# A change to a kernel

A Trainium2 kernel in raw Bass. Each change is traced through the code before it is run; then its result is given, and at the end why.

## The inputs

From the reference program:

~~~python
kernel_name = 'mk_adj_resnorm_d4_adj_r2_f11c4b'
~~~

The reference program's inputs, by name, type and shape:

~~~text
x: float32 [8, 1024, 64]
adj: float32 [8, 1024, 1024]
nodemask: float32 [8, 1024]
L0_gnn_t: float32 []
L0_gnn_W1: float32 [128, 64]
L0_gnn_b1: float32 [64]
L0_gnn_W2: float32 [64, 64]
L0_gnn_b2: float32 [64]
L0_gnn_E1: float32 [128, 64]
L0_gnn_be1: float32 [64]
L0_gnn_E2: float32 [64, 1]
L0_gnn_be2: float32 [1]
L1_gnn_weight: float32 [64, 64]
L1_gnn_bias: float32 [64]
L2_gnn_W_embed: float32 [64, 128]
L2_gnn_Wl: float32 [3, 128, 128]
L2_gnn_bl: float32 [3, 128]
L2_gnn_W_proj: float32 [128, 64]
L2_gnn_b_proj: float32 [64]
L3_gnn_W0: float32 [64, 128]
L3_gnn_b0: float32 [128]
L3_gnn_W1: float32 [128, 128]
L3_gnn_b1: float32 [128]
L3_gnn_W2: float32 [128, 128]
L3_gnn_b2: float32 [128]
L3_gnn_Wout: float32 [128, 64]
L3_gnn_bout: float32 [64]
~~~

## The kernel

This version passes the check below.

~~~python
from contextlib import ExitStack
import numpy as np
import concourse.bass as bass
from concourse import mybir
P = 128
B, N, D, HID = 8, 1024, 64, 128
CH = N // P
HALF = N // 2
HC = CH // 2
PAIRS = B // 2
SLOTS = CH // 2
EPS = 1e-5
F32 = mybir.dt.float32
F32R = mybir.dt.float32r
ALU = mybir.AluOpType
ACT = mybir.ActivationFunctionType
AX_X = mybir.AxisListType.X
EXACT = ["ones"]
SPLIT = ["w1b", "dec0"]
WIDE = ["enc1", "enc2", "dec1", "dec2", "w1a"]
NARROW = ["w2", "gcn", "proj", "dout"]
N_EXACT = len(EXACT) * P
N_SPLIT = N_EXACT + len(SPLIT) * P
N_WHOLE = len(WIDE) * P + len(NARROW) * D
HI_COL = {n: i * P for i, n in enumerate(EXACT + SPLIT + ["enc0"])}
WHOLE_COL = {n: i * P for i, n in enumerate(WIDE)}
WHOLE_COL |= {n: len(WIDE) * P + i * D for i, n in enumerate(NARROW)}
EMBED, ENC0, N_STAGE = N_SPLIT, N_SPLIT + P, N_SPLIT + 2 * P
BCOL = {"enc1": 0, "enc2": 128, "dec1": 256, "dec2": 384, "w2": 512, "gcn": 576, "proj": 640, "dout": 704,
        "tanh": 768, "enc0": 769, "dec0": 770}
N_BIAS = 771
DENSE_AT = {(k, s): (5, 22) for k in range(8) for s in range(2)}
DENSE_AT |= {(0, 0): (8, 18), (0, 1): (8, 15), (7, 1): (10, 10), (1, 0): (5, 16), (1, 1): (5, 16)}
X_TERM_AT = (28, None)
LN_OF = {0: 0, 1: 1, 4: 2, 7: 3}
LIFT_OF = {2: 0, 5: 1}
MSG_OF = {2: 0, 3: 1, 5: 2, 6: 3}
LIFT_W = {2: "enc0", 5: "dec0"}
MSG_W = {2: "enc1", 3: "enc2", 5: "dec1", 6: "dec2"}
NODE_W = {1: "gcn", 4: "proj", 7: "dout"}
NARROW_K = (0, 1, 2, 5)
ORDER = [(k, s) for k in range(8) for s in range(2)]
FILLS = [(k, s) for k in (0, 1, 2, 5) for s in range(2)]
def graph_networks(nc: bass.Bass, x, x_feat, adj_t, mask, weights, whole, biases, out):
    with ExitStack() as ctx:
        def sb(name, shape, dt=F32):
            return ctx.enter_context(nc.sbuf_tensor(name, shape, dt))
        def sem(name):
            return ctx.enter_context(nc.semaphore(name))
        def sems(name, n):
            return [sem(f"{name}{i}") for i in range(n)]
        a_hi = [sb(f"a_hi{s}", [P, CH, N], F32R) for s in range(2)]
        a_lo = [sb(f"a_lo{s}", [P, CH, N], F32R) for s in range(2)]
        raw = sb("raw", [P, CH, N])
        stat = [sb(f"stat{s}", [P, CH, 2 * HID], F32R) for s in range(2)]
        feat_hi = sb("feat_hi", [P, N], F32R)
        feat_lo = sb("feat_lo", [P, N], F32R)
        rows = [sb(f"rows{s}", [P, N]) for s in range(2)]
        work = [sb(f"work{s}", [P, N]) for s in range(2)]
        xn = [sb(f"xn{s}", [P, CH, D]) for s in range(2)]
        x_in = sb("x_in", [P, CH, D])
        spare = sb("spare", [P, CH, D])
        xt = [sb(f"xt{s}", [P, HALF]) for s in range(2)]
        mk = [sb(f"mk{s}", [P, CH]) for s in range(2)]
        w_hi = sb("w_hi", [P, N_SPLIT + P], F32R)
        w_lo = sb("w_lo", [P, N_SPLIT + P - N_EXACT], F32R)
        w_whole = sb("w_whole", [P, N_WHOLE])
        bias = sb("bias", [P, N_BIAS])
        ln_s = [sb(f"ln_s{s}", [P, CH]) for s in range(2)]
        ln_q = [sb(f"ln_q{s}", [P, CH]) for s in range(2)]
        ln_d = [sb(f"ln_d{s}", [P, CH]) for s in range(2)]
        idle = sb("idle", [P, 1])
        ln_r = [sb(f"ln_r{s}", [P, CH]) for s in range(2)]
        eps = sb("eps", [P, 1])
        eps_set = sem("eps_set")
        table_loaded = sem("table_loaded")
        stage_w = raw[:, CH - 2:CH, :].rearrange("p c n -> p (c n)")
        y = [work[s][:, 0:HALF].rearrange("p (c d) -> p c d", d=D) for s in range(2)]
        sq = [work[s][:, HALF:N].rearrange("p (c d) -> p c d", d=D) for s in range(2)]
        agg = [ctx.enter_context(nc.psum_tensor(f"agg{s}", [P, N], F32)) for s in range(2)]
        den = [ctx.enter_context(nc.psum_tensor(f"den{s}", [P, N], F32)) for s in range(2)]
        w_loaded = sem("w_loaded")
        w_rounded = sem("w_rounded")
        w_product = sem("w_product")
        w_ready = sem("w_ready")
        whole_loaded = sem("whole_loaded")
        bias_loaded = sem("bias_loaded")
        x_loaded = sem("x_loaded")
        mask_loaded = sems("mask_loaded", 2)
        raw_loaded = sems("raw_loaded", SLOTS)
        out_stored = sem("out_stored")
        a_freed = sems("a_freed", 2)
        a_hi_ready = sems("a_hi_ready", SLOTS)
        a_lo_ready = sems("a_lo_ready", SLOTS)
        rows_added = sem("rows_added")
        bias_masked = sem("bias_masked")
        xb_ready = sems("xb_ready", 2)
        agg_done = sems("agg_done", 2)
        pre_done = sems("pre_done", 2)
        node_done = sems("node_done", 2)
        rows_done = sems("rows_done", 2)
        lift_done = sems("lift_done", 2)
        msg_done = sems("msg_done", 2)
        xt_loaded = sems("xt_loaded", 2)
        work_ready = sems("work_ready", 2)
        feat_hi_ready = sem("feat_hi_ready")
        feat_lo_ready = sem("feat_lo_ready")
        rows_ready = sems("rows_ready", 2)
        lifted = sems("lifted", 2)
        msg_biased = sems("msg_biased", 2)
        stat_hi_ready = sems("stat_hi_ready", 2)
        stat_ready = sems("stat_ready", 2)
        y_masked = sem("y_masked")
        y_done = sems("y_done", 2)
        ln_sum = sems("ln_sum", 2)
        ln_centered = sems("ln_centered", 2)
        ln_squared = sems("ln_squared", 2)
        ln_sqsum = sems("ln_sqsum", 2)
        ln_std = sems("ln_std", 2)
        ln_rstd = sems("ln_rstd", 2)
        ln_scaled = sems("ln_scaled", 2)
        def begins(u):
            return isinstance(u, int) and u == 0
        def batch(s, u):
            return u * 2 + s
        def n_agg(k, h, u):
            return u * 16 + (2 * k + h + 1)
        def n_stat(k, h, u):
            return u * 16 + (2 * k + h + 1)
        def n_residual(k, u):
            return u * 4 + (LN_OF[k] + 1)
        def n_node(k, h, u):
            return u * 8 + (2 * LN_OF[k] + h + 1)
        def n_work(k, h, u):
            return u * 16 + (2 * k + h + 1)
        def n_half(h, u):
            return u * 2 + (h + 1)
        def n_lift(k, h, u):
            return u * 4 + (2 * LIFT_OF[k] + h + 1)
        def n_msg(k, h, u):
            return u * 8 + (2 * MSG_OF[k] + h + 1)
        def n_fill(k, s, h, u):
            return u * (2 * len(FILLS)) + (2 * FILLS.index((k, s)) + h + 1)
        def cols(h):
            return slice(h * HALF, (h + 1) * HALF)
        def per_node(a, h=None):
            if h is None:
                return a.unsqueeze(2).to_broadcast([P, CH, D])
            return a[:, h * HC:(h + 1) * HC].unsqueeze(2).to_broadcast([P, HC, D])
        def per_feature(name):
            return bias[:, BCOL[name]:BCOL[name] + D].unsqueeze(1).to_broadcast([P, CH, D])
        def stat_hi(s, k, h):
            return stat[s][:, h * HC:(h + 1) * HC, 0:D if k in NARROW_K else HID]
        def stat_lo(s, k, h):
            w = D if k in NARROW_K else HID
            return stat[s][:, h * HC:(h + 1) * HC, w:2 * w]
        def chunks(h):
            return slice(h * HC, (h + 1) * HC)
        def half_of(a, h):
            return a[:, h * HC:(h + 1) * HC, :]
        def node_form(a, h):
            return a[:, cols(h)].rearrange("p (c n) -> p c n", n=HID)
        def first_x(s, u):
            return xn[1] if s == 1 and begins(u) else x_in
        block = ctx.enter_context(nc.Block())
        @block.sync
        def _(sp):
            def load_raw(s, u, first=None, slots=range(SLOTS)):
                b = batch(s, u)
                if first is None and slots[0] == 0:
                    sp.wait_ge(a_lo_ready[0], b)
                for j in first or slots:
                    if first is None:
                        sp.wait_ge(rows_added, (b - 1) * (CH - 1) + (2 * j + 1))
                        if j > 0:
                            sp.wait_ge(a_lo_ready[j], b)
                    sp.dma_start(raw[:, 2 * j:2 * j + 2, :], adj_t[b, :, 2 * j:2 * j + 2, :]).then_inc(raw_loaded[j], 16)
            def load_x(s, u, last_s=None, last_u=None):
                if last_s is not None:
                    sp.wait_ge(xb_ready[last_s], last_u * 4 + 1)
                    sp.wait_ge(stat_ready[last_s], n_stat(0, 1, last_u))
                sp.dma_start(first_x(s, u)[:], x[batch(s, u)]).then_inc(x_loaded, 16)
            def load_x_features(s, u):
                if not begins(u):
                    sp.wait_ge(pre_done[s], n_half(1, u - 1))
                sp.dma_start(xt[s][:], x_feat[batch(s, u)]).then_inc(xt_loaded[s], 16)
            def load_mask(s, u):
                if not begins(u):
                    sp.wait_ge(out_stored, (batch(s, u) - 1) * 16)
                sp.dma_start(mk[s][:], mask[batch(s, u)]).then_inc(mask_loaded[s], 16)
            def store(s, u):
                sp.wait_ge(ln_scaled[s], n_node(7, 1, u))
                sp.dma_start(out[batch(s, u)], spare[:]).then_inc(out_stored, 16)
            load_x(0, 0)
            load_raw(0, 0, first=range(0, 1))
            sp.dma_start(stage_w[:, 0:N_STAGE], weights).then_inc(w_loaded, 16)
            load_raw(0, 0, first=range(1, SLOTS - 1))
            sp.wait_ge(w_ready, 1)
            load_raw(0, 0, first=range(SLOTS - 1, SLOTS))
            load_x(1, 0)
            load_x_features(0, 0)
            load_raw(1, 0, slots=range(0, 1))
            sp.dma_start(bias[:], biases).then_inc(bias_loaded, 16)
            sp.dma_start(w_whole[:], whole).then_inc(whole_loaded, 16)
            load_raw(1, 0, slots=range(1, SLOTS))
            load_x_features(1, 0)
            load_mask(0, 0)
            load_mask(1, 0)
            def pair(u, more):
                if more:
                    load_raw(0, u + 1)
                    load_x(0, u + 1, 1, u)
                    load_x_features(0, u + 1)
                    load_raw(1, u + 1, slots=range(0, 2))
                store(0, u)
                if more:
                    load_x(1, u + 1, 0, u + 1)
                    load_x_features(1, u + 1)
                    load_raw(1, u + 1, slots=range(2, SLOTS))
                    load_mask(0, u + 1)
                store(1, u)
                if more:
                    load_mask(1, u + 1)
            with sp.Fori(0, PAIRS - 1) as u:
                pair(u, True)
            pair(PAIRS - 1, False)
            sp.wait_ge(out_stored, 16 * B)
        @block.gpsimd
        def _(pool):
            def add_rows(s, u, j):
                b = batch(s, u)
                pool.wait_ge(raw_loaded[j], (b + 1) * 16)
                at = b * (CH - 1) + 2 * j
                if j == 0:
                    if not begins(u):
                        pool.wait_ge(lifted[s], u * 4)
                    nc.gpsimd.tensor_tensor(rows[s][:], raw[:, 0], raw[:, 1], ALU.add).then_inc(rows_added, 1)
                    return
                for c in range(2):
                    pool.wait_ge(rows_added, at - 1 + c)
                    nc.gpsimd.tensor_tensor(rows[s][:], rows[s][:], raw[:, 2 * j + c], ALU.add).then_inc(rows_added, 1)
            def residual0(s, u):
                if begins(u):
                    pool.wait_ge(bias_loaded, 16)
                pool.wait_ge(x_loaded, (batch(s, u) + 1) * 16)
                if not begins(u):
                    pool.wait_ge(y_done[s], u * 8)
                elif s == 1:
                    pool.wait_ge(stat_ready[1], n_stat(0, 1, 0))
                nc.gpsimd.tensor_tensor(xn[s][:], first_x(s, u)[:], per_feature("w2"), ALU.add).then_inc(xb_ready[s], 1)
            def take_batch(s, u):
                j = SLOTS - 1
                if s == 0:
                    for i in range(SLOTS):
                        add_rows(s, u, i)
                if not begins(u):
                    pool.wait_ge(a_hi_ready[j], batch(s, u) + 1)
                    nc.gpsimd.tensor_tensor(a_lo[s][:, 2 * j:2 * j + 2], raw[:, 2 * j:2 * j + 2],
                                            a_hi[s][:, 2 * j:2 * j + 2].bitcast(F32), ALU.subtract).then_inc(a_lo_ready[j], 1)
                residual0(s, u)
                if s == 1:
                    for i in range(SLOTS):
                        add_rows(s, u, i)
            def residual(s, u, k):
                if k > 0:
                    n = u * 4 + (2 * (LN_OF[k] - 1) + s + 1)
                    for r in range(2):
                        pool.wait_ge(mask_loaded[r], (u + 1) * 16)
                    pool.wait_ge(xb_ready[1 - s], n_residual(k, u) + s)
                    nc.gpsimd.tensor_tensor(spare[:], per_node(mk[s][:]), per_feature("proj" if k == 1 else "dout"),
                                            ALU.mult).then_inc(bias_masked, 1)
                    pool.wait_ge(bias_masked, n)
                pool.wait_ge(stat_ready[s], n_stat(k + 1, 1, u))
                term = per_feature("gcn") if k == 0 else spare[:]
                nc.gpsimd.tensor_tensor(xn[s][:], xn[s][:], term, ALU.add).then_inc(xb_ready[s], 1)
            take_batch(0, 0)
            take_batch(1, 0)
            def pair(u, more):
                for k in (0, 1, 4):
                    for s in range(2):
                        residual(s, u, k)
                if more:
                    for s in range(2):
                        take_batch(s, u + 1)
            with pool.Fori(0, PAIRS - 1) as u:
                pair(u, True)
            pair(PAIRS - 1, False)
        @block.scalar
        def _(act):
            def split_adj(s, u, freed, slots=range(SLOTS)):
                b = batch(s, u)
                for j in slots:
                    act.wait_ge(raw_loaded[j], (b + 1) * 16)
                    if freed is not None:
                        if j < SLOTS - 1:
                            act.wait_ge(a_freed[s], freed * (SLOTS - 1) + (j + 1))
                        else:
                            act.wait_ge(agg_done[s], n_agg(7, 1, freed))
                    nc.scalar.activation(a_hi[s][:, 2 * j:2 * j + 2], raw[:, 2 * j:2 * j + 2], ACT.Copy).then_inc(a_hi_ready[j], 1)
            def round_x(s, u, last):
                act.wait_ge(x_loaded, (batch(s, u) + 1) * 16)
                if last is not None:
                    act.wait_ge(agg_done[s], n_agg(7, 1, last))
                for h in range(2):
                    nc.scalar.activation(stat_hi(s, 0, h), half_of(first_x(s, u), h), ACT.Copy).then_inc(stat_hi_ready[s], 1)
            def fill(k, s, u):
                for h in range(2):
                    if k == 0 and s == 0:
                        if not begins(u):
                            act.wait_ge(lift_done[1], (u - 1) * 4 + (2 * LIFT_OF[5] + h + 1))
                    elif k == 0:
                        act.wait_ge(pre_done[0], n_half(h, u))
                    elif k == 1 and s == 0:
                        act.wait_ge(pre_done[1], n_half(h, u))
                    elif k == 1:
                        act.wait_ge(rows_done[0], n_half(h, u))
                    elif k == 2 and s == 0:
                        act.wait_ge(rows_done[1], n_half(h, u))
                    elif s == 1:
                        act.wait_ge(lift_done[0], n_lift(k, h, u))
                    else:
                        act.wait_ge(lift_done[1], n_lift(2, h, u))
                    if k == 1:
                        act.wait_ge(rows_added, (batch(s, u) + 1) * (CH - 1))
                        source = rows[s]
                    else:
                        act.wait_ge(agg_done[s], n_agg(k, h, u))
                        source = agg[s]
                    nc.scalar.activation(feat_hi[:, cols(h)], source[:, cols(h)], ACT.Copy).then_inc(feat_hi_ready, 1)
            def take_aggregate(k, s, u):
                for h in range(2):
                    act.wait_ge(agg_done[s], n_agg(k, h, u))
                    nc.scalar.activation(work[s][:, cols(h)], agg[s][:, cols(h)],
                                         ACT.Copy if k == 1 else ACT.Relu).then_inc(work_ready[s], 1)
            def load_table(fn, loads):
                act.wait_ge(table_loaded, loads)
                nc.scalar.activation(idle[:], eps[:], fn).then_inc(table_loaded, 1)
            def norm_squares(k, s, u):
                for h in range(2):
                    act.wait_ge(ln_centered[s], n_node(k, h, u))
                    nc.scalar.activation(half_of(sq[s], h), half_of(y[s], h), ACT.Square).then_inc(ln_squared[s], 1)
            def norm_scale(k, s, u):
                for h in range(2):
                    act.wait_ge(ln_sqsum[s], n_node(k, h, u))
                    c = slice(h * HC, (h + 1) * HC)
                    nc.scalar.activation(ln_d[s][:, c], ln_q[s][:, c], ACT.Sqrt, bias=eps[:, 0:1], scale=1.0 / D).then_inc(ln_std[s], 1)
                if k < 7:
                    for h in range(2):
                        act.wait_ge(ln_scaled[s], n_node(k, h, u))
                        nc.scalar.activation(stat_hi(s, k + 1, h), half_of(xn[s], h), ACT.Copy).then_inc(stat_hi_ready[s], 1)
            def norm(k, s, u):
                norm_squares(k, s, u)
                norm_scale(k, s, u)
            def finish(k, s, u):
                if k == 0:
                    load_table(ACT.Tanh, u * 4 + (2 * s + 1))
                    for h in range(2):
                        act.wait_ge(pre_done[s], n_half(h, u))
                        nc.scalar.activation(work[s][:, cols(h)], den[s][:, cols(h)], ACT.Tanh,
                                             bias=bias[:, BCOL["tanh"]:BCOL["tanh"] + 1]).then_inc(work_ready[s], 1)
                    load_table(ACT.Sqrt, u * 4 + (2 * s + 2))
                elif k in LIFT_OF:
                    fill(k, s, u)
                    for h in range(2):
                        act.wait_ge(lifted[s], n_lift(k, h, u))
                        nc.scalar.activation(work[s][:, cols(h)], work[s][:, cols(h)], ACT.Relu).then_inc(work_ready[s], 1)
                else:
                    take_aggregate(k, s, u)
                if k == 1:
                    fill(k, s, u)
                if k in MSG_OF:
                    for h in range(2):
                        act.wait_ge(msg_biased[s], n_msg(k, h, u))
                        nc.scalar.activation(stat_hi(s, k + 1, h), node_form(work[s], h), ACT.Copy).then_inc(stat_hi_ready[s], 1)
            def take_rows(s, u):
                for h in range(2):
                    act.wait_ge(rows_done[s], n_half(h, u))
                    nc.scalar.activation(rows[s][:, cols(h)], agg[s][:, cols(h)], ACT.Copy).then_inc(rows_ready[s], 1)
            act.wait_ge(eps_set, 1)
            nc.scalar.activation(idle[:], eps[:], ACT.Tanh).then_inc(table_loaded, 1)
            round_x(0, 0, None)
            split_adj(0, 0, None)
            round_x(1, 0, None)
            split_adj(1, 0, None, range(0, 1))
            fill(0, 0, 0)
            split_adj(1, 0, None, range(1, 2))
            act.wait_ge(bias_loaded, 16)
            finish(0, 0, 0)
            split_adj(1, 0, None, range(2, SLOTS))
            norm(0, 0, 0)
            def pair(u, more):
                fill(0, 1, u)
                finish(0, 1, u)
                norm(0, 1, u)
                for k, s in ORDER[2:-2]:
                    finish(k, s, u)
                    if k in LN_OF:
                        norm(k, s, u)
                    if k == 1:
                        take_rows(s, u)
                finish(7, 0, u)
                if more:
                    split_adj(0, u + 1, u)
                    round_x(0, u + 1, u)
                norm(7, 0, u)
                finish(7, 1, u)
                if more:
                    split_adj(1, u + 1, u, range(0, 1))
                    round_x(1, u + 1, u)
                    split_adj(1, u + 1, u, range(1, 2))
                    fill(0, 0, u + 1)
                    split_adj(1, u + 1, u, range(2, SLOTS))
                    finish(0, 0, u + 1)
                    norm_squares(7, 1, u)
                    norm(0, 0, u + 1)
                    norm_scale(7, 1, u)
                else:
                    norm(7, 1, u)
            with act.Fori(0, PAIRS - 1) as u:
                pair(u, True)
            pair(PAIRS - 1, False)
        @block.vector
        def _(dve):
            def split_adj(s, u, slots=range(SLOTS - 1)):
                b = batch(s, u)
                for j in slots:
                    dve.wait_ge(a_hi_ready[j], b + 1)
                    nc.vector.tensor_tensor(a_lo[s][:, 2 * j:2 * j + 2], raw[:, 2 * j:2 * j + 2],
                                            a_hi[s][:, 2 * j:2 * j + 2].bitcast(F32), ALU.subtract).then_inc(a_lo_ready[j], 1)
            def split_stat(s, u, k, source):
                for h in range(2):
                    dve.wait_ge(stat_hi_ready[s], n_stat(k, h, u))
                    nc.vector.tensor_tensor(stat_lo(s, k, h), source(h), stat_hi(s, k, h).bitcast(F32),
                                            ALU.subtract).then_inc(stat_ready[s], 1)
            def fill(k, s, u):
                for h in range(2):
                    dve.wait_ge(feat_hi_ready, n_fill(k, s, h, u))
                    nc.vector.tensor_tensor(feat_lo[:, cols(h)], (rows if k == 1 else agg)[s][:, cols(h)],
                                            feat_hi[:, cols(h)].bitcast(F32), ALU.subtract).then_inc(feat_lo_ready, 1)
            def add_row_bias(k, s, u):
                b = BCOL[LIFT_W[k]]
                for h in range(2):
                    if k == 2:
                        dve.wait_ge(rows_ready[s], n_half(h, u))
                    dve.wait_ge(lift_done[s], n_lift(k, h, u))
                    nc.vector.scalar_tensor_tensor(out=work[s][:, cols(h)], in0=rows[s][:, cols(h)], scalar=bias[:, b:b + 1],
                                                   in1=den[s][:, cols(h)], op0=ALU.mult, op1=ALU.add).then_inc(lifted[s], 1)
            def add_msg_bias(k, s, u):
                source = agg[s] if k in LIFT_OF else den[s]
                b = BCOL[MSG_W[k]]
                b_all = bias[:, b:b + HID].unsqueeze(1).to_broadcast([P, HC, HID])
                for h in range(2):
                    dve.wait_ge(msg_done[s], n_msg(k, h, u))
                    nc.vector.tensor_tensor(node_form(work[s], h), node_form(source, h), b_all, ALU.add).then_inc(msg_biased[s], 1)
                split_stat(s, u, k + 1, lambda h: node_form(work[s], h))
            def norm_source(k, s):
                return [(agg if k == 0 else den)[s][:, h * HALF:h * HALF + HC * D].rearrange("p (c d) -> p c d", d=D) for h in range(2)]
            def mask_source(k, s, u):
                source = norm_source(k, s)
                dve.wait_ge(mask_loaded[s], (u + 1) * 16)
                for h in range(2):
                    dve.wait_ge(node_done[s], n_node(k, h, u))
                    nc.vector.tensor_tensor(half_of(y[s], h), source[h], per_node(mk[s], h), ALU.mult).then_inc(y_masked, 1)
            def norm_center(k, s, u):
                source = norm_source(k, s)
                dve.wait_ge(xb_ready[s], n_residual(k, u))
                for h in range(2):
                    if k >= 4:
                        dve.wait_ge(y_masked, u * 8 + (4 * (LN_OF[k] - 2) + 2 * s + h + 2))
                        nc.vector.tensor_tensor(half_of(y[s], h), half_of(y[s], h), half_of(xn[s], h), ALU.add).then_inc(y_done[s], 1)
                    else:
                        dve.wait_ge(node_done[s], n_node(k, h, u))
                        nc.vector.tensor_tensor(half_of(y[s], h), source[h], half_of(xn[s], h), ALU.add).then_inc(y_done[s], 1)
                for h in range(2):
                    dve.wait_ge(y_done[s], n_node(k, h, u))
                    nc.vector.tensor_reduce(ln_s[s][:, chunks(h)], half_of(y[s], h), AX_X, ALU.add).then_inc(ln_sum[s], 1)
                for h in range(2):
                    dve.wait_ge(ln_sum[s], n_node(k, h, u))
                    nc.vector.scalar_tensor_tensor(out=half_of(y[s], h), in0=per_node(ln_s[s], h), scalar=-1.0 / D, in1=half_of(y[s], h),
                                                   op0=ALU.mult, op1=ALU.add).then_inc(ln_centered[s], 1)
            def norm_scale(k, s, u):
                for h in range(2):
                    dve.wait_ge(ln_squared[s], n_node(k, h, u))
                    nc.vector.tensor_reduce(ln_q[s][:, chunks(h)], half_of(sq[s], h), AX_X, ALU.add).then_inc(ln_sqsum[s], 1)
                if k == 7:
                    if s == 0:
                        dve.wait_ge(mask_loaded[1], (u + 1) * 16)
                    else:
                        dve.wait_ge(out_stored, batch(0, u) * 16 + 16)
                    for r in range(2):
                        dve.wait_ge(xb_ready[r], n_residual(7, u))
                for h in range(2):
                    dve.wait_ge(ln_std[s], n_node(k, h, u))
                    nc.vector.reciprocal(ln_r[s][:, chunks(h)], ln_d[s][:, chunks(h)]).then_inc(ln_rstd[s], 1)
                for h in range(2):
                    dve.wait_ge(ln_rstd[s], n_node(k, h, u))
                    nc.vector.tensor_tensor(half_of(spare if k == 7 else xn[s], h), half_of(y[s], h), per_node(ln_r[s], h),
                                            ALU.mult).then_inc(ln_scaled[s], 1)
                if k < 7:
                    split_stat(s, u, k + 1, lambda h: half_of(xn[s], h))
            def norm(k, s, u):
                if k >= 4:
                    mask_source(k, s, u)
                norm_center(k, s, u)
                norm_scale(k, s, u)
            def finish(k, s, u):
                if k in (1, 2, 5):
                    fill(k, s, u)
                if k in LIFT_OF:
                    add_row_bias(k, s, u)
                if k in MSG_OF:
                    add_msg_bias(k, s, u)
                if k in LN_OF:
                    norm(k, s, u)
            nc.vector.memset(eps[:], EPS).then_inc(eps_set, 1)
            nc.vector.memset(ln_s[0][:], 0.0).then_inc(y_masked, 1)
            dve.wait_ge(x_loaded, 16)
            split_stat(0, 0, 0, lambda h: half_of(first_x(0, 0), h))
            dve.wait_ge(w_loaded, 16)
            nc.vector.tensor_copy(w_hi[:, 0:N_SPLIT], stage_w[:, 0:N_SPLIT]).then_inc(w_rounded, 1)
            dve.wait_ge(w_rounded, 1)
            nc.vector.tensor_tensor(w_lo[:, 0:N_SPLIT - N_EXACT], stage_w[:, N_EXACT:N_SPLIT],
                                    w_hi[:, N_EXACT:N_SPLIT].bitcast(F32), ALU.subtract)
            dve.wait_ge(w_product, 1)
            nc.vector.tensor_copy(w_hi[:, N_SPLIT:N_SPLIT + P], den[1][:, 0:P]).then_inc(w_rounded, 1)
            dve.wait_ge(w_rounded, 2)
            nc.vector.tensor_tensor(w_lo[:, N_SPLIT - N_EXACT:], den[1][:, 0:P], w_hi[:, N_SPLIT:N_SPLIT + P].bitcast(F32),
                                    ALU.subtract).then_inc(w_ready, 1)
            split_adj(0, 0, range(SLOTS))
            dve.wait_ge(x_loaded, 32)
            split_stat(1, 0, 0, lambda h: half_of(first_x(1, 0), h))
            split_adj(1, 0, range(0, 1))
            fill(0, 0, 0)
            split_adj(1, 0, range(1, SLOTS))
            norm(0, 0, 0)
            def pair(u, more):
                fill(0, 1, u)
                norm(0, 1, u)
                for k, s in ORDER[2:-2]:
                    finish(k, s, u)
                if more:
                    split_adj(0, u + 1)
                    split_stat(0, u + 1, 0, lambda h: half_of(x_in, h))
                norm(7, 0, u)
                if more:
                    split_adj(1, u + 1, range(0, 1))
                    split_stat(1, u + 1, 0, lambda h: half_of(x_in, h))
                    split_adj(1, u + 1, range(1, 2))
                    fill(0, 0, u + 1)
                    mask_source(7, 1, u)
                    split_adj(1, u + 1, range(2, SLOTS - 1))
                    norm_center(7, 1, u)
                    norm(0, 0, u + 1)
                    norm_scale(7, 1, u)
                else:
                    norm(7, 1, u)
            with dve.Fori(0, PAIRS - 1) as u:
                pair(u, True)
            pair(PAIRS - 1, False)
        @block.tensor
        def _(pe):
            def w(part, name):
                at = HI_COL[name] - (N_EXACT if part is w_lo else 0)
                return part[:, at:at + P]
            def feature_layer(target, terms, h, start=True, stop=True):
                for i, (wt, src) in enumerate(terms):
                    ins = nc.tensor.matmul(target[:, cols(h)], wt, src[:, cols(h)],
                                           start=(start and i == 0), stop=(stop and i == len(terms) - 1))
                return ins
            def split_terms(name):
                return [(w(w_hi, name), feat_hi), (w(w_hi, name), feat_lo), (w(w_lo, name), feat_hi)]
            def node_layer(target, s, name, width, h):
                at = WHOLE_COL[name]
                for i in range(HC):
                    c, out_at = h * HC + i, h * HALF + i * width
                    ins = nc.tensor.matmul(target[:, out_at:out_at + width], work[s][:, c * P:(c + 1) * P],
                                           w_whole[:, at:at + width], start=True, stop=True)
                return ins
            def first_dense(k, s, u):
                for h in range(2):
                    if k == 0:
                        pe.wait_ge(feat_lo_ready, n_fill(k, s, h, u))
                        feature_layer(den[s], split_terms("w1b"), h, start=False).then_inc(pre_done[s], 1)
                    elif k in LIFT_OF:
                        pe.wait_ge(feat_lo_ready, n_fill(k, s, h, u))
                        feature_layer(den[s], split_terms(LIFT_W[k]), h).then_inc(lift_done[s], 1)
                    elif k in MSG_OF:
                        pe.wait_ge(work_ready[s], n_work(k, h, u))
                        node_layer(den[s], s, MSG_W[k], HID, h).then_inc(msg_done[s], 1)
                    else:
                        pe.wait_ge(work_ready[s], n_work(k, h, u))
                        node_layer(den[s], s, NODE_W[k], D, h).then_inc(node_done[s], 1)
            def second_dense(k, s, u):
                for h in range(2):
                    if k == 0:
                        pe.wait_ge(work_ready[s], n_work(k, h, u))
                        node_layer(agg[s], s, "w2", D, h).then_inc(node_done[s], 1)
                    elif k == 1:
                        pe.wait_ge(feat_lo_ready, n_fill(k, s, h, u))
                        feature_layer(agg[s], [(w(w_hi, "ones"), feat_hi), (w(w_hi, "ones"), feat_lo)], h).then_inc(rows_done[s], 1)
                    elif k in LIFT_OF:
                        pe.wait_ge(work_ready[s], n_work(k, h, u))
                        node_layer(agg[s], s, MSG_W[k], HID, h).then_inc(msg_done[s], 1)
            def x_term(s, u):
                pe.wait_ge(xt_loaded[s], (u + 1) * 16)
                if s == 1:
                    pe.wait_ge(y_masked, u * 8 + 1)
                elif not begins(u):
                    pe.wait_ge(y_masked, u * 8 - 1)
                at = WHOLE_COL["w1a"]
                for h in range(2):
                    on = slice(h * D, (h + 1) * D)
                    nc.tensor.matmul(den[s][:, cols(h)], w_whole[on, at:at + P], xt[s][on, :], start=True, stop=False)
            def aggregate(k, s, u, start, stop):
                if k in NARROW_K:
                    terms = [(a_hi, slice(0, P)), (a_lo, slice(0, P))]
                else:
                    terms = [(a_hi, slice(0, P)), (a_hi, slice(P, 2 * P)), (a_lo, slice(0, P))]
                last = len(terms) - 1
                if k == 0:
                    steps = [(c, i, h) for c in range(CH) for i in range(len(terms)) for h in range(2)]
                else:
                    steps = [(c, i, h) for h in range(2) for c in range(CH) for i in range(len(terms))]
                for n, (c, i, h) in list(enumerate(steps))[start:stop]:
                    if n == 0 or (c == HC and i == 0 and h == 0):
                        pe.wait_ge(stat_ready[s], n_stat(k, c // HC, u))
                    if k == 2 and c == 0 and i == 0:
                        pe.wait_ge(rows_ready[s], n_half(h, u))
                    if k == 0 and c % 2 == 0 and i == 0 and h == 0:
                        pe.wait_ge(a_lo_ready[c // 2], batch(s, u) + 1)
                    src, at = terms[i]
                    ins = nc.tensor.matmul(agg[s][:, cols(h)], stat[s][:, c, at], src[s][:, c, cols(h)],
                                           start=(c == 0 and i == 0), stop=(c == CH - 1 and i == last))
                    if c == CH - 1 and i == last:
                        ins.then_inc(agg_done[s], 1)
                    elif k == 7 and h == 1 and c % 2 == 1 and i == last:
                        ins.then_inc(a_freed[s], 1)
            def stage(k, s, u, k0, s0, u0):
                first, second = DENSE_AT[k0, s0]
                aggregate(k, s, u, 0, first)
                first_dense(k0, s0, u0)
                if k == 0:
                    aggregate(k, s, u, first, second)
                    second_dense(k0, s0, u0)
                    aggregate(k, s, u, second, X_TERM_AT[s])
                    x_term(s, u)
                    if X_TERM_AT[s]:
                        aggregate(k, s, u, X_TERM_AT[s], None)
                else:
                    aggregate(k, s, u, first, second)
                    second_dense(k0, s0, u0)
                    aggregate(k, s, u, second, None)
            pe.wait_ge(w_loaded, 16)
            nc.tensor.matmul(den[1][:, 0:P], stage_w[:, EMBED:EMBED + P], stage_w[:, ENC0:ENC0 + P],
                             start=True, stop=True).then_inc(w_product, 1)
            pe.wait_ge(w_ready, 1)
            aggregate(0, 0, 0, 0, None)
            pe.wait_ge(whole_loaded, 16)
            x_term(0, 0)
            def pair(u, more):
                for (k0, s0), (k, s) in zip(ORDER, ORDER[1:]):
                    stage(k, s, u, k0, s0, u)
                if more:
                    stage(0, 0, u + 1, 7, 1, u)
                else:
                    first_dense(7, 1, u)
            with pe.Fori(0, PAIRS - 1) as u:
                pair(u, True)
            pair(PAIRS - 1, False)
def kernel(**inputs):
    import concourse.bacc as bacc
    from concourse.bass_utils import run_bass_kernel_spmd
    a = {k: np.asarray(v) for k, v in inputs.items()}
    def nodes(v):
        return np.ascontiguousarray(v.reshape(B, CH, P, -1).transpose(0, 2, 1, 3))
    def twice(v):
        return np.concatenate([v, v], axis=0)
    w1 = a["L0_gnn_W1"]
    parts = {
        "ones": np.ones((P, P), np.float32),
        "w1b": np.tile(w1[D:], (2, 2)), "w1a": np.tile(w1[:D], (2, 2)),
        "enc1": a["L2_gnn_Wl"][1], "enc2": a["L2_gnn_Wl"][2],
        "dec0": twice(a["L3_gnn_W0"]), "dec1": a["L3_gnn_W1"], "dec2": a["L3_gnn_W2"],
        "w2": np.concatenate([a["L0_gnn_W2"], np.zeros_like(a["L0_gnn_W2"])]), "gcn": twice(a["L1_gnn_weight"]),
        "proj": a["L2_gnn_W_proj"], "dout": a["L3_gnn_Wout"],
    }
    embed = a["L2_gnn_W_embed"].T
    weights = np.concatenate([parts[n] for n in EXACT + SPLIT] + [embed, embed, a["L2_gnn_Wl"][0]], axis=1)
    whole = np.concatenate([parts[n] for n in WIDE + NARROW], axis=1)
    along = [a["L2_gnn_bl"][1], a["L2_gnn_bl"][2], a["L3_gnn_b1"], a["L3_gnn_b2"],
             a["L0_gnn_b2"], a["L1_gnn_bias"], a["L2_gnn_b_proj"], a["L3_gnn_bout"]]
    down = [np.tile(a["L0_gnn_b1"], 2), a["L2_gnn_bl"][0], a["L3_gnn_b0"]]
    biases = np.concatenate([np.tile(np.concatenate(along), (P, 1)), np.stack(down, axis=1)], axis=1)
    arrays = {
        "x": nodes(a["x"]),
        "x_feat": np.ascontiguousarray(a["x"].reshape(B, 2, HALF, D).transpose(0, 1, 3, 2).reshape(B, P, HALF)),
        "adj_t": nodes(a["adj"].transpose(0, 2, 1)),
        "mask": np.ascontiguousarray(a["nodemask"].reshape(B, CH, P).transpose(0, 2, 1)),
        "weights": np.ascontiguousarray(weights),
        "whole": np.ascontiguousarray(whole),
        "biases": np.ascontiguousarray(biases),
    }
    nc = bacc.Bacc("TRN2", target_bir_lowering=False, num_devices=1, dynamic_dma_scratch_size=1024)
    aps = {n: nc.dram_tensor(n, v.shape, mybir.dt.from_np(v.dtype), kind="ExternalInput").ap() for n, v in arrays.items()}
    out = nc.dram_tensor("out", (B, P, CH, D), F32, kind="ExternalOutput").ap()
    graph_networks(nc, aps["x"], aps["x_feat"], aps["adj_t"], aps["mask"], aps["weights"], aps["whole"], aps["biases"], out)
    r = run_bass_kernel_spmd(nc, [arrays], core_ids=[0])
    return np.ascontiguousarray(r.results[0]["out"].transpose(0, 2, 1, 3)).reshape(B, N, D)
~~~

## The check

Each version is built for the chip and then run in the instruction-level simulator with its race detector on. The run must end, and the outputs must be finite and agree with the reference within bounds. A version can fail by a data race, a semaphore race, a deadlock, NaN or inf, wrong values, a read of memory that it has not written, or a refusal by the build. The simulator fills memory that was never written with NaN and refuses most reads of bytes that still belong to an earlier tile. The race detector takes semaphore waits and drains, with what follows from them, as order. Queue order serves between TensorE's matmuls and transposes, except in the row-tile case below; on another engine it does not order a compute instruction's write after an earlier compute instruction's read, whatever the distance. It also counts as data races, when nothing orders them, two engines on one PSUM bank and 32-partition quadrant, reads included; two matmuls from different row tiles of one tiling mode into one bank and quadrant; and two Pool instructions in which different Q7 cores both read or both write the same 16 partitions, the cores being counted from each operand's start partition. A wait on an engine's compute instruction covers its earlier compute instructions. Most reads of SBUF or PSUM bytes last written under another tensor's name are refused, padding included.

## Change 1, to the kernel above

~~~diff
--- before.py
+++ after.py
@@ -17,18 +17,19 @@
 AX_X = mybir.AxisListType.X
 EXACT = ["ones"]
 SPLIT = ["w1b", "dec0"]
-WIDE = ["enc1", "enc2", "dec1", "dec2", "w1a"]
+WIDE = ["w1a", "enc1", "enc2", "dec1", "dec2"]
 NARROW = ["w2", "gcn", "proj", "dout"]
 N_EXACT = len(EXACT) * P
 N_SPLIT = N_EXACT + len(SPLIT) * P
 N_WHOLE = len(WIDE) * P + len(NARROW) * D
 HI_COL = {n: i * P for i, n in enumerate(EXACT + SPLIT + ["enc0"])}
-WHOLE_COL = {n: i * P for i, n in enumerate(WIDE)}
-WHOLE_COL |= {n: len(WIDE) * P + i * D for i, n in enumerate(NARROW)}
+WHOLE = ["w1a", "w2", "gcn", "proj", "dout", "enc1", "enc2", "dec1", "dec2"]
+WHOLE_COL = {n: sum(D if m in NARROW else P for m in WHOLE[:i]) for i, n in enumerate(WHOLE)}
 EMBED, ENC0, N_STAGE = N_SPLIT, N_SPLIT + P, N_SPLIT + 2 * P
-BCOL = {"enc1": 0, "enc2": 128, "dec1": 256, "dec2": 384, "w2": 512, "gcn": 576, "proj": 640, "dout": 704,
-        "tanh": 768, "enc0": 769, "dec0": 770}
+BCOL = {"tanh": 0, "enc0": 1, "dec0": 2, "w2": 3, "gcn": 67, "proj": 131, "dout": 195,
+        "enc1": 259, "enc2": 387, "dec1": 515, "dec2": 643}
 N_BIAS = 771
+WHOLE_FIRST, BIAS_FIRST = P + D, 3 + D
 DENSE_AT = {(k, s): (5, 22) for k in range(8) for s in range(2)}
 DENSE_AT |= {(0, 0): (8, 18), (0, 1): (8, 15), (7, 1): (10, 10), (1, 0): (5, 16), (1, 1): (5, 16)}
 X_TERM_AT = (28, None)
@@ -74,7 +75,7 @@
         eps = sb("eps", [P, 1])
         eps_set = sem("eps_set")
         table_loaded = sem("table_loaded")
-        stage_w = raw[:, CH - 2:CH, :].rearrange("p c n -> p (c n)")
+        stage_w = rows[1]
         y = [work[s][:, 0:HALF].rearrange("p (c d) -> p c d", d=D) for s in range(2)]
         sq = [work[s][:, HALF:N].rearrange("p (c d) -> p c d", d=D) for s in range(2)]
         agg = [ctx.enter_context(nc.psum_tensor(f"agg{s}", [P, N], F32)) for s in range(2)]
@@ -192,17 +193,16 @@
                 sp.wait_ge(ln_scaled[s], n_node(7, 1, u))
                 sp.dma_start(out[batch(s, u)], spare[:]).then_inc(out_stored, 16)
             load_x(0, 0)
-            load_raw(0, 0, first=range(0, 1))
+            load_raw(0, 0, first=range(SLOTS))
+            load_raw(1, 0, slots=range(0, 1))
             sp.dma_start(stage_w[:, 0:N_STAGE], weights).then_inc(w_loaded, 16)
-            load_raw(0, 0, first=range(1, SLOTS - 1))
-            sp.wait_ge(w_ready, 1)
-            load_raw(0, 0, first=range(SLOTS - 1, SLOTS))
+            sp.dma_start(bias[:, 0:BIAS_FIRST], biases[:, 0:BIAS_FIRST]).then_inc(bias_loaded, 16)
+            sp.dma_start(w_whole[:, 0:WHOLE_FIRST], whole[:, 0:WHOLE_FIRST]).then_inc(whole_loaded, 16)
+            load_x_features(0, 0)
             load_x(1, 0)
-            load_x_features(0, 0)
-            load_raw(1, 0, slots=range(0, 1))
-            sp.dma_start(bias[:], biases).then_inc(bias_loaded, 16)
-            sp.dma_start(w_whole[:], whole).then_inc(whole_loaded, 16)
             load_raw(1, 0, slots=range(1, SLOTS))
+            sp.dma_start(w_whole[:, WHOLE_FIRST:], whole[:, WHOLE_FIRST:]).then_inc(whole_loaded, 16)
+            sp.dma_start(bias[:, BIAS_FIRST:], biases[:, BIAS_FIRST:]).then_inc(bias_loaded, 16)
             load_x_features(1, 0)
             load_mask(0, 0)
             load_mask(1, 0)
@@ -234,6 +234,8 @@
                 if j == 0:
                     if not begins(u):
                         pool.wait_ge(lifted[s], u * 4)
+                    elif s == 1:
+                        pool.wait_ge(w_ready, 1)
                     nc.gpsimd.tensor_tensor(rows[s][:], raw[:, 0], raw[:, 1], ALU.add).then_inc(rows_added, 1)
                     return
                 for c in range(2):
@@ -275,6 +277,7 @@
                 nc.gpsimd.tensor_tensor(xn[s][:], xn[s][:], term, ALU.add).then_inc(xb_ready[s], 1)
             take_batch(0, 0)
             take_batch(1, 0)
+            pool.wait_ge(bias_loaded, 32)
             def pair(u, more):
                 for k in (0, 1, 4):
                     for s in range(2):
@@ -516,6 +519,7 @@
             nc.vector.memset(ln_s[0][:], 0.0).then_inc(y_masked, 1)
             dve.wait_ge(x_loaded, 16)
             split_stat(0, 0, 0, lambda h: half_of(first_x(0, 0), h))
+            split_adj(0, 0, range(SLOTS))
             dve.wait_ge(w_loaded, 16)
             nc.vector.tensor_copy(w_hi[:, 0:N_SPLIT], stage_w[:, 0:N_SPLIT]).then_inc(w_rounded, 1)
             dve.wait_ge(w_rounded, 1)
@@ -526,13 +530,13 @@
             dve.wait_ge(w_rounded, 2)
             nc.vector.tensor_tensor(w_lo[:, N_SPLIT - N_EXACT:], den[1][:, 0:P], w_hi[:, N_SPLIT:N_SPLIT + P].bitcast(F32),
                                     ALU.subtract).then_inc(w_ready, 1)
-            split_adj(0, 0, range(SLOTS))
             dve.wait_ge(x_loaded, 32)
             split_stat(1, 0, 0, lambda h: half_of(first_x(1, 0), h))
             split_adj(1, 0, range(0, 1))
             fill(0, 0, 0)
             split_adj(1, 0, range(1, SLOTS))
             norm(0, 0, 0)
+            dve.wait_ge(bias_loaded, 32)
             def pair(u, more):
                 fill(0, 1, u)
                 norm(0, 1, u)
@@ -577,6 +581,8 @@
                                            w_whole[:, at:at + width], start=True, stop=True)
                 return ins
             def first_dense(k, s, u):
+                if k == 1:
+                    pe.wait_ge(whole_loaded, 32)
                 for h in range(2):
                     if k == 0:
                         pe.wait_ge(feat_lo_ready, n_fill(k, s, h, u))
@@ -650,13 +656,13 @@
                     aggregate(k, s, u, first, second)
                     second_dense(k0, s0, u0)
                     aggregate(k, s, u, second, None)
+            aggregate(0, 0, 0, 0, None)
             pe.wait_ge(w_loaded, 16)
             nc.tensor.matmul(den[1][:, 0:P], stage_w[:, EMBED:EMBED + P], stage_w[:, ENC0:ENC0 + P],
                              start=True, stop=True).then_inc(w_product, 1)
-            pe.wait_ge(w_ready, 1)
-            aggregate(0, 0, 0, 0, None)
             pe.wait_ge(whole_loaded, 16)
             x_term(0, 0)
+            pe.wait_ge(w_ready, 1)
             def pair(u, more):
                 for (k0, s0), (k, s) in zip(ORDER, ORDER[1:]):
                     stage(k, s, u, k0, s0, u)
@@ -686,11 +692,11 @@
     }
     embed = a["L2_gnn_W_embed"].T
     weights = np.concatenate([parts[n] for n in EXACT + SPLIT] + [embed, embed, a["L2_gnn_Wl"][0]], axis=1)
-    whole = np.concatenate([parts[n] for n in WIDE + NARROW], axis=1)
-    along = [a["L2_gnn_bl"][1], a["L2_gnn_bl"][2], a["L3_gnn_b1"], a["L3_gnn_b2"],
-             a["L0_gnn_b2"], a["L1_gnn_bias"], a["L2_gnn_b_proj"], a["L3_gnn_bout"]]
+    whole = np.concatenate([parts[n] for n in WHOLE], axis=1)
+    along = [a["L0_gnn_b2"], a["L1_gnn_bias"], a["L2_gnn_b_proj"], a["L3_gnn_bout"],
+             a["L2_gnn_bl"][1], a["L2_gnn_bl"][2], a["L3_gnn_b1"], a["L3_gnn_b2"]]
     down = [np.tile(a["L0_gnn_b1"], 2), a["L2_gnn_bl"][0], a["L3_gnn_b0"]]
-    biases = np.concatenate([np.tile(np.concatenate(along), (P, 1)), np.stack(down, axis=1)], axis=1)
+    biases = np.concatenate([np.stack(down, axis=1), np.tile(np.concatenate(along), (P, 1))], axis=1)
     arrays = {
         "x": nodes(a["x"]),
         "x_feat": np.ascontiguousarray(a["x"].reshape(B, 2, HALF, D).transpose(0, 1, 3, 2).reshape(B, P, HALF)),
~~~

### Trace

1. The diff, in order.
   - Constants: the column order of `w_whole` (`WHOLE`, `WHOLE_COL`) and `bias` (`BCOL`); `WHOLE_FIRST`=128+64=192, `BIAS_FIRST`=3+64=67.
   - `stage_w` moves from `raw[:, 6:8]` to `rows[1]`.
   - SP prologue: all four raw slots of batch 0 first, then raw slot 0 of batch 1, the weights, a first part of `bias` and of `w_whole`, features, x, the other raw slots, then second parts of `w_whole` and `bias` on the same semaphores.
   - Pool: `w_ready` before the first add into `rows[1]`; `bias_loaded` >= 32 before the loop.
   - DVE: `split_adj(0, 0)` before the weight work; `bias_loaded` >= 32 before the loop.
   - PE: `whole_loaded` >= 32 in `first_dense` for k=1; the aggregate of batch 0 before the weight product; `w_ready` after `x_term(0, 0)`.
   - Host: `whole` and `biases` are concatenated in the new order.

2. Column maps. `WHOLE` gives w1a 0, w2 128, gcn 192, proj 256, dout 320, enc1 384, enc2 512, dec1 640, dec2 768, ending at 896. `N_WHOLE`=5*128+4*64=896, which agrees. The host concatenates `parts[n] for n in WHOLE`. The bias map is 3 single columns, then four of 64 from 3, 67, 131, 195, then four of 128 from 259 to 771. The host puts `down` (tanh, enc0, dec0) first, then `along` in w2, gcn, proj, dout, enc1, enc2, dec1, dec2 order. Both maps match.

3. Is `stage_w = rows[1]` large and free enough? `N_STAGE`=384+256=640 columns against 1024, both F32. The first write to `rows[1]` is the weights DMA, so nothing precedes it. Its readers are the PE product (waits `w_loaded`), then two DVE operations. The next writer is Pool's `rows[1] = raw[:,0]+raw[:,1]` at s=1, u=0, now behind `pool.wait_ge(w_ready, 1)`. `w_ready` is incremented by the last DVE weight instruction; a wait on it covers earlier DVE reads, and DVE itself waited on `w_product`, so the PE read is ordered too. The name is one tensor, so no read sees foreign bytes. Closed.

4. Can the new order deadlock? SP issues raw 0 to 3 without waits. `load_raw(1, 0, slots=range(0, 1))` waits `a_lo_ready[0]` >= 1 and `rows_added` >= 1. DVE reaches `split_adj(0, 0)` after `x_loaded` >= 16 and ACT's rounding, both served. Pool's adds of batch 0 need only raw. SP then issues the weights, so PE's aggregate (needs `a_lo_ready` 0..3 and `stat_ready`), then `w_loaded`, then the product run. DVE waits `w_product`, then signals `w_ready`. ACT's `round_x(1, 0)` needs `x_loaded` 32, issued before raw slots 1..3 of batch 1, and those need `a_lo_ready[1..3]` >= 1 and `rows_added` 3, 5, 7, all from batch 0. No cycle appears.

5. PSUM. The product writes `den[1]` columns 0..127, and DVE reads them twice before `w_ready`. `x_term(0, 0)` writes `den[0]`, which is another pair of banks (1024 fp32 is 4 KiB, two banks each). The next PE write to `den[1]`, in `x_term(1, 0)`, comes after PE's `w_ready` wait. PE first reads `w_hi` in `first_dense(0, 0, 0)`, also after it. The moved aggregate touches only `agg[0]`. Closed.

6. First-part readers. `x_term` reads w1a (0..127) and `second_dense` k=0 reads w2 (128..191), both inside 192. `residual0` reads bias 3..66 and ACT tanh reads column 0, inside 67. gcn on Pool follows its 32 wait; DVE's enc0 and message biases follow its own; PE's gcn weights follow `whole_loaded` >= 32 in k=1. Coverage of bytes holds if each count means what it is taken to mean.

7. Does it? Two DMAs now share `whole_loaded`, each adding 16, and two share `bias_loaded`. Question: can the second be in flight before the first has reached 16? Between the two `whole` issues SP runs `load_x_features(0, 0)` (no wait at u=0), `load_x(1, 0)` (no wait), and `load_raw(1, 0, slots=range(1, SLOTS))` with `rows_added` 3, 5, 7 and `a_lo_ready[1..3]` >= 1. `rows_added` up to 7 comes from Pool's batch 0 adds, which precede `residual0` and its `bias_loaded` wait. `a_lo_ready` comes from DVE, which by then has waited on `x_loaded` and `a_hi_ready` only. ACT's `a_hi_ready` for batch 0 precedes its `bias_loaded` wait. None of these waits follows from the first `whole` or first `bias` DMA landing.

8. So `pe.wait_ge(whole_loaded, 16)` is not ordered before the second DMA's increments. The same holds for `pool.wait_ge(bias_loaded, 16)` in `residual0` and `act.wait_ge(bias_loaded, 16)`. The Trainium skill's page DMA: Bandwidth & Descriptors states that completion is not FIFO per issuing engine, and that two DMAs in flight on one semaphore can satisfy a count of 16 with a mixture of their partial increments. A wait for 16 can therefore be met by increments of either DMA. The 32 waits are sound, since both have then landed in full.

9. For contrast, `x_loaded` is also shared and also moved. Before `load_x(1, 0)` SP has waited `a_lo_ready[0]` >= 1, which DVE gives only after `dve.wait_ge(x_loaded, 16)`. The first x has landed before the second is issued, so that wait is unambiguous. `raw_loaded[j]` is similar: the batch 1 issue follows `a_lo_ready[j]`, hence batch 0's landing. `w_loaded` has one DMA. The two split loads have no such link.

10. Weighing: layout, `stage_w` aliasing, PSUM and liveness close. What remains is ambiguity of the 16 waits on `bias_loaded` and `whole_loaded`, present by structure on every schedule for a detector that goes by order. A data race on `w_whole[:, 0:192]` or `bias[:, 0:67]` is the consequence, but the semaphore itself is met first. The doubt is whether the detector treats DMAs of one queue as ordered; the skill page gives no such order. The forecast is a semaphore race.

Verdict before the run: it fails with a semaphore race (chance of passing: 17 in 100).

### Result

The version failed with a semaphore race.

~~~text
SemaphoreRace: SP (I-74) increments semaphore 106:whole_loaded from 16 to 32 and is not ordered after PE (I-2082)'s wait for it >= 16, which can be met by SP (I-62) (incremented it to 16) and also by this update: on hardware the wait may pass after either.
~~~

## Trying a fix

Steps 7 and 8 found this: SP (I-62) and SP (I-74) are the two `whole` loads, and PE (I-2082) waits `whole_loaded` >= 16. `bias_loaded` has the same slip. SP must see each first load's 16 before issuing the second; that orders I-74 after I-62's increment without new semaphores.

~~~diff
--- before.py
+++ after.py
@@ -202,5 +202,7 @@
             load_x(1, 0)
             load_raw(1, 0, slots=range(1, SLOTS))
+            sp.wait_ge(whole_loaded, 16)
             sp.dma_start(w_whole[:, WHOLE_FIRST:], whole[:, WHOLE_FIRST:]).then_inc(whole_loaded, 16)
+            sp.wait_ge(bias_loaded, 16)
             sp.dma_start(bias[:, BIAS_FIRST:], biases[:, BIAS_FIRST:]).then_inc(bias_loaded, 16)
             load_x_features(1, 0)
~~~

Each second increment now follows the full 16 of the first, so a wait for 16 on PE, Pool or ACT can be met only by the first load, and the waits for 32 keep their meaning. The first loads are already issued and depend on no later event, so the SP waits add no cycle. The remaining risk is a different race hidden behind the first message, in the moved weight work or `rows[1]`; the trace of those orders holds. Chance of passing: 88 in 100.

The patched version passed the check.

The run confirms that the two SP waits close the race and add no deadlock; the patched version was not run on a chip. The patch cures the fault for both semaphores. The `bias_loaded` wait was not tried alone, so no run proves it needed. "SP must see each first load's 16" is too strong: a semaphore of its own for each second load would also serve. Given up is any overlap between a first load and its second.

## Why change 1 failed

The message applies this rule: an increment that a wait for 16 does not count must be ordered after that wait, or after the increments that the wait counts. SP (I-74) was ordered after neither. The skill page about DMA gives the reason on a chip: completion is not FIFO per issuing engine, and a shared semaphore can reach 16 from a mixture. Before the change `whole_loaded` and `bias_loaded` had one DMA each, so a wait for 16 had one meaning.

A chip can be harmed: the page reports stale data read on trn2 from two in-flight DMAs on one semaphore, so `x_term` could read an unlanded `w1a`. This kernel on a chip: not run.

The trace in hindsight. The forecast was right. Steps 7 and 8 decided it.

Step 7 is false where it says DVE "has waited on `x_loaded` and `a_hi_ready` only": `split_stat(0, 0, 0, ...)` comes first and also waits for `stat_hi_ready[0]`, 1 and then 2. ACT raises that in `round_x` without touching either constant load, so the finding stands.

The result settles step 10's doubt for this semaphore: the detector does not treat the increments of these two DMAs issued from SP as ordered. The patched version keeps step 9's shared `x_loaded` and passes, in line with that step. The `bias_loaded` half of step 8 is not named by the message.

To carry over. When one load is split into two DMAs on the same semaphore, check that the second is issued only after something that follows the first one's landing; otherwise a wait for the first count of 16 can be met by either.
